# Causal linear attention followed by a routed mixture-of-experts feed-forward layer

A Trainium2 kernel in raw Bass, and a series of changes to it. Each change is traced through the code, then its result is given.

The kernel walks 32 chunks of 128 rows: each is normalised, projected to query, key, value and gate logits, passed through chunked linear attention with a running state in PS[6] and SS, added to the residual and stored to `scr`. The routing code, on VectorE and TensorE, then picks one expert per row and builds row indices `ids` and expert numbers `es` for 39 steps, each of which gathers 128 rows, runs the expert's two matrix products with weights split into fp16 parts, and scatters the result to `out`. Every engine has its own list of instructions and waits, and `do`, unless called with `sig=False`, or `dma` returns a token that names a semaphore and the count its instruction brings it to. Tokens are kept in `tk` by name and chunk; `g` looks one up while the lists are being built and gives None when it has not been recorded yet, and `wait` skips None. Ordering between engines therefore rests on which tokens exist when an instruction is appended.

## The inputs

The reference program's inputs, by name, type and shape:

~~~text
L0_attn_x: float32 [4, 1024, 256]
L0_attn_w_attn: float32 [768, 256]
L0_attn_w_proj: float32 [256, 256]
L0_ffn_gate_w: float32 [8, 256]
L0_ffn_gate_b: float32 [8]
L0_ffn_expert_bias: float32 [8]
L0_ffn_w1: float32 [8, 256, 1024]
L0_ffn_b1: float32 [8, 1024]
L0_ffn_w2: float32 [8, 1024, 256]
L0_ffn_b2: float32 [8, 256]
~~~

## The kernel

This version passes the check below.

~~~python
from contextlib import ExitStack
import concourse.bass as bass
from concourse import mybir
F32 = mybir.dt.float32
F16 = mybir.dt.float16
BF16 = mybir.dt.bfloat16
I32 = mybir.dt.int32
ALU = mybir.AluOpType
ACT = mybir.ActivationFunctionType
X_AX = mybir.AxisListType.X
B, T, D = 4, 1024, 256
NT = B * T
NC = NT // 128
CPB = T // 128
H = 16
E = 8
F = 1024
NS = NT // 128 + E - 1
XSH = 10
C_ID, C_MASK, C_BD, C_HM, C_WT, C_SL, C_T, C_N = (0, 128, 256, 384, 392, 400, 439, 440)
D_RST, D_P, D_C32, D_N = (0, 256, 384, 416)
class Engine:
    def __init__(self, sem):
        self.sem, self.count, self.items, self.seen = sem, 0, [], {}
    def wait(self, *tokens):
        for t in tokens:
            if t is None:
                continue
            sem, v = t
            if self.seen.get(id(sem), 0) < v:
                self.seen[id(sem)] = v
                self.items.append(lambda e, sem=sem, v=v: e.wait_ge(sem, v))
    def do(self, fn, *tokens, sig=True):
        self.wait(*tokens)
        if sig:
            self.count += 1
            self.items.append(lambda e: fn(e).then_inc(self.sem, 1))
            return (self.sem, self.count)
        self.items.append(fn)
        return None
    def dma(self, fn, slot, *tokens):
        self.wait(*tokens)
        slot.count += 16
        self.items.append(lambda e: fn(e).then_inc(slot.sem, 16))
        return (slot.sem, slot.count)
    def run(self, e):
        for f in self.items:
            f(e)
class Slot:
    def __init__(self, sem):
        self.sem, self.count = sem, 0
def program(nc, x, wall, wp, gb, eb, w1, b1, w2, b2, cst, cst2, tri, out):
    ctx = ExitStack()
    with ctx:
        def sb(name, shape, dt):
            return ctx.enter_context(nc.sbuf_tensor(name, shape, dt))
        def sem(name):
            return ctx.enter_context(nc.semaphore(name))
        def slot(name):
            return Slot(sem(name))
        PS = [ctx.enter_context(nc.psum_tensor(f"ps{i}", [128, 512], F32)) for i in range(8)]
        W = sb("W", [128, E * 8192], F16)
        ST = sb("ST", [128, 4096], F32)
        CT = sb("CT", [128, C_N], F32)
        XR = [sb(f"XR{i}", [128, 512], F32) for i in range(3)]
        xT = sb("xT", [128, 2, 128], F32)
        WA = sb("WA", [128, 2, 776], F32)
        WP = sb("WP", [128, 2, 256], F32)
        QK = sb("QK", [128, 512], F32)
        VB = [sb(f"VB{i}", [128, 16 * 128], F32) for i in range(2)]
        qkT = sb("qkT", [128, 4, 128], F32)
        QM = sb("QM", [128, 16, 128], F32)
        SM = sb("SM", [128, 16, 128], F32)
        CU = sb("CU", [128, 2, 128], F32)
        PR = sb("PR", [128, 2, 128], F32)
        RC = sb("RC", [128, 256], F32)
        yT = sb("yT", [128, 2, 128], F32)
        SS = sb("SS", [128, 2, 128], F32)
        L = sb("L", [128, NC, E], F32)
        GBE = sb("GBE", [128, 2, E], F32)
        st6 = sb("st6", [128, 6], F32)
        mv = sb("mv", [128, 2], F32)
        rs = sb("rs", [128, 1], F32)
        nv = sb("nv", [128, 4], F32)
        nvi = sb("nvi", [128, 1], I32)
        tri16 = sb("tri16", [128, 128], BF16)
        one16 = sb("one16", [128, 128], BF16)
        id16 = sb("id16", [128, 128], F16)
        B1 = sb("B1", [128, E, 8], F32)
        B1S = sb("B1S", [128, E * 8], F32)
        MX = sb("MX", [128, E, 2], F32)
        MXA = sb("MXA", [128, E, 2], F32)
        BM = sb("BM", [128, E], F32)
        BMA = sb("BMA", [128, E], F32)
        ea = sb("ea", [128, E, 2], I32)
        eb1 = sb("eb1", [128, E], I32)
        Eh = sb("Eh", [128, E], I32)
        ti = sb("ti", [128, E, 4], I32)
        SC = sb("SC", [128, E, 4], I32)
        TA = sb("TA", [128, E], F32)
        TG = sb("TG", [128, E], F32)
        es = sb("es", [128, NS], I32)
        ids = sb("ids", [128, NS], I32)
        scr = nc.dram_tensor("scr", [NT, 512], F32, kind="Internal").ap()
        outr = out.rearrange("b t d -> (b t) d")
        xr = x.rearrange("b t d -> (b t) d")
        pe, ve, ac, po, sp = (Engine(sem(n)) for n in ("s_pe", "s_ve", "s_ac", "s_po", "s_sp"))
        def cc(a, n, p=128):
            return CT[0:p, a:a + n]
        k_ct, k_wa, k_wp, k_sm = slot("k_ct"), slot("k_wa"), slot("k_wp"), slot("k_sm")
        k_x = [slot(f"k_x{i}") for i in range(3)]
        k_st = slot("k_st")
        k_scr = [slot(f"k_scr{i}") for i in range(3)]
        def load_x(c):
            return sp.dma(lambda e: e.dma_start(XR[c % 3][:, 256:512], xr[c * 128:(c + 1) * 128, :]),
                          k_x[c % 3], *t_free.get(c, ()))
        t_free = {}
        t_x = {}
        t_x[0] = load_x(0)
        t_ct = sp.dma(lambda e: e.dma_start(CT[:, :], cst), k_ct)
        t_wa = sp.dma(lambda e: e.dma_start(WA[:, :, :], wall), k_wa)
        t_x[1] = load_x(1)
        t_gb = sp.dma(lambda e: e.dma_start(GBE[:, 0, :], gb), k_sm)
        t_eb = sp.dma(lambda e: e.dma_start(GBE[:, 1, :], eb), k_sm)
        t_b1 = sp.dma(lambda e: e.dma_start(B1[:, :, :], b1), k_sm)
        t_wp = sp.dma(lambda e: e.dma_start(WP[:, :, :], wp), k_wp)
        z0 = po.do(lambda e: e.memset(VB[0][:, :], 0.0))
        z1 = po.do(lambda e: e.memset(VB[1][:, :], 0.0))
        t_zv = [z0, z1]
        t_one = po.do(lambda e: e.memset(one16[:, :], 1.0))
        t_tr = sp.dma(lambda e: e.dma_start(QM[:, 0, :], tri), slot("k_tri"))
        t_tri = po.do(lambda e: e.tensor_copy(tri16[:, :], QM[:, 0, :]), t_tr)
        t_id16 = po.do(lambda e: e.tensor_copy(id16[:, :], cc(C_ID, 128)), t_ct)
        def load_w(ex, *tokens):
            a = sp.dma(lambda e: e.dma_start(ST[:, 0:2048], w1[ex]), k_st, *tokens)
            b = sp.dma(lambda e: e.dma_start(ST[:, 2048:4096], w2[ex]), k_st)
            return b
        t_st = load_w(0)
        tk = {}
        def g(what, c):
            return tk.get((what, c))
        def stage_norm(c):
            xb = XR[c % 3]
            a = ve.do(lambda e: e.bn_stats(st6[:, :], xb[:, 256:512]), t_x[c])
            a = ve.do(lambda e: e.bn_aggr(mv[:, :], st6[:, :]), a)
            a = ve.do(lambda e: e.tensor_scalar(nv[:, 0:1], mv[:, 1:2], 1e-5, None, ALU.add), a)
            a = ve.do(lambda e: e.tensor_scalar(nvi[:, 0:1], nv[:, 0:1].bitcast(I32), 1, None,
                                                ALU.logical_shift_right), a)
            a = ve.do(lambda e: e.tensor_scalar(rs[:, :].bitcast(I32), nvi[:, 0:1], -1.0, float(0x5f3759df),
                                                ALU.mult, ALU.add), a)
            for _ in range(3):
                a = po.do(lambda e: e.tensor_scalar(nv[:, 1:2], rs[:, :], rs[:, 0:1], nv[:, 0:1],
                                                    ALU.mult, ALU.mult), a)
                a = po.do(lambda e: e.tensor_scalar(nv[:, 2:3], nv[:, 1:2], -0.5, 1.5, ALU.mult, ALU.add), a)
                a = po.do(lambda e: e.tensor_tensor(rs[:, :], rs[:, :], nv[:, 2:3], ALU.mult), a)
            tk["rs", c] = a
        def stage_xn(c):
            xb = XR[c % 3]
            tk["xn", c] = ve.do(lambda e: e.tensor_scalar(
                xb[:, 0:256], xb[:, 256:512], mv[:, 0:1], rs[:, 0:1], ALU.subtract, ALU.mult),
                tk["rs", c])
        def pe_xt(c):
            for k in range(2):
                a = pe.do(lambda e, k=k: e.transpose(PS[7][:, k * 128:(k + 1) * 128],
                                                     XR[c % 3][:, k * 128:(k + 1) * 128], cc(C_ID, 128)),
                          g("xn", c), t_ct, g("res", c - 3), g("xT", c - 1), sig=(k == 1))
            tk["pxT", c] = a
            tk["xT", c] = ac.do(lambda e: e.activation(
                xT[:, :, :], PS[7][:, 0:256].rearrange("p (k n) -> p k n", k=2), ACT.Copy),
                a, g("pvg", c - 1))
        def pe_qk(c):
            for k in range(2):
                a = pe.do(lambda e, k=k: e.matmul(PS[0][:, :], xT[:, k, :], WA[:, k, 0:512],
                                                  start=(k == 0), stop=(k == 1)),
                          t_wa, g("xT", c), g("qk", c - 1), sig=(k == 1))
            tk["pqk", c] = a
            tk["re", c] = ac.do(lambda e: e.activation(QK[:, :], PS[0][:, :], ACT.Relu), a,
                                g("pqT", c - 1), g("pst", c - 1))
            tk["ex", c] = ac.do(lambda e: e.activation(PS[0][:, :], PS[0][:, :], ACT.Exp), tk["re", c])
            tk["qk", c] = ve.do(lambda e: e.scalar_tensor_tensor(
                QK[:, :], PS[0][:, :], 1.0, QK[:, :], ALU.min, ALU.add), tk["ex", c])
        def pe_vg(c):
            for k in range(2):
                a = pe.do(lambda e, k=k: e.matmul(PS[1][:, 0:264], xT[:, k, :], WA[:, k, 512:776],
                                                  start=(k == 0), stop=(k == 1)),
                          g("xT", c), g("lg", c - 1), sig=(k == 1))
            tk["pvg", c] = a
            vb = VB[c % 2]
            for q in range(2):
                dst = vb[:, q * 1024:(q + 1) * 1024]
                dst = bass_diag(dst)
                b = ve.do(lambda e, q=q, dst=dst: e.tensor_copy(
                    dst, PS[1][:, q * 128:(q + 1) * 128].rearrange("p (h e) -> p h e", h=8)),
                    a, t_zv[c % 2], g("ppv", c - 2), g("pst", c - 2))
            tk["v", c] = b
            tk["lg", c] = ve.do(lambda e: e.tensor_tensor(L[:, c, :], PS[1][:, 256:264], GBE[:, 0, :], ALU.add),
                                t_gb, t_b1)
        def bass_diag(ap):
            return ap.rearrange("p (h e) -> p h e", h=8)[:, :, 0:16]
        def pe_tr(c):
            for i in range(4):
                a = pe.do(lambda e, i=i: e.transpose(PS[2][:, i * 128:(i + 1) * 128],
                                                     QK[:, i * 128:(i + 1) * 128], cc(C_ID, 128)),
                          g("qk", c), g("qm0", c - 1), g("qkT", c - 1), sig=(i == 3))
            tk["pqT", c] = a
            tk["qkT", c] = ac.do(lambda e: e.activation(
                qkT[:, :, :], PS[2][:, :].rearrange("p (k n) -> p k n", k=4), ACT.Copy),
                a, g("ppv", c - 1), g("cum", c - 1), g("pr", c - 1))
            qa = qkT[:, 0:1, :].broadcast_to((128, 8, 128))
            hm = cc(C_HM, 8).rearrange("p (h o) -> p h o", o=1).broadcast_to((128, 8, 128))
            tk["qm0", c] = ve.do(lambda e: e.tensor_tensor(QM[:, 0:8, :], qa, hm, ALU.mult),
                                 tk["qkT", c], g("psc", c - 1), t_tri)
            for h in range(8):
                b = ac.do(lambda e, h=h: e.activation(QM[:, 8 + h, :], qkT[:, 1, :], ACT.Copy,
                                                      scale=cc(C_HM + h, 1)), tk["qkT", c], g("psc", c - 1),
                          sig=(h == 7))
            tk["qm1", c] = b
            for q in range(2):
                init = 0.0 if c % CPB == 0 else CL[:, q:q + 1]
                tk["cum", c] = ve.do(lambda e, q=q, init=init: e.tensor_tensor_scan(
                    CU[:, q, :], onef[:, :], qkT[:, 2 + q, :], init, ALU.mult, ALU.add),
                    t_onef, g("cl", c - 1), g("pr", c - 1))
            tk["cl", c] = ve.do(lambda e: e.tensor_copy(CL[:, :], CU[:, :, 127]), tk["cum", c])
            tk["pr", c] = po.do(lambda e: e.tensor_tensor(PR[:, :, :], CU[:, :, :], qkT[:, 0:2, :], ALU.mult),
                                tk["cum", c], tk["qkT", c], g("pden", c - 1))
        def pe_sc(c, i):
            bank = PS[3 + i % 2]
            gr = i // 2
            a = pe.do(lambda e: e.matmul(bank[:, :], qkT[:, 2 + gr, :],
                                         QM[:, 4 * i:4 * i + 4, :].rearrange("p h n -> p (h n)"),
                                         start=True, stop=True),
                      g("qkT", c), g("qm0", c) if gr == 0 else g("qm1", c), t_tri,
                      g("sm", (c, i - 2)) if i >= 2 else g("sm", (c - 1, i + 2)))
            if i == 3:
                tk["psc", c] = a
            msk = CT[:, C_MASK:C_MASK + 128].rearrange("p (o n) -> p o n", o=1).broadcast_to((128, 4, 128))
            tk["sm", (c, i)] = ve.do(lambda e: e.tensor_tensor(
                SM[:, 4 * i:4 * i + 4, :], bank[:, :].rearrange("p (h n) -> p h n", h=4), msk, ALU.mult),
                a, g("ppv", c - 1))
        def pe_pv(c, q):
            first = c % CPB == 0
            vb = VB[c % 2]
            dst = PS[5][:, q * 128:(q + 1) * 128]
            if not first:
                pe.do(lambda e: e.matmul(dst, SS[:, q, :], qkT[:, q, :], start=True, stop=False),
                      g("ss", c - 1), g("y", c - 1), sig=False)
            for h in range(8):
                hh = 8 * q + h
                a = pe.do(lambda e, h=h, hh=hh: e.matmul(
                    dst, vb[:, q * 1024 + h * 112:q * 1024 + h * 112 + 128], SM[:, hh, :],
                    start=(first and h == 0), stop=(h == 7)),
                    g("v", c), g("sm", (c, hh // 4)), g("y", c - 1), sig=(h == 7))
            if q == 1:
                tk["ppv", c] = a
        def pe_den(c):
            a = pe.do(lambda e: e.matmul(PS[5][:, 256:512], cc(C_BD, 128),
                                         PR[:, :, :].rearrange("p q n -> p (q n)"), start=True, stop=True),
                      g("pr", c), g("y", c - 1))
            tk["pden", c] = a
            b = ve.do(lambda e: e.tensor_scalar(RC[:, :], PS[5][:, 256:512], 1e-6, None, ALU.add),
                      a, g("ppv", c))
            b = ve.do(lambda e: e.reciprocal(RC[:, :], RC[:, :]), b)
            tk["y", c] = ve.do(lambda e: e.tensor_tensor(
                yT[:, :, :], PS[5][:, 0:256].rearrange("p (q n) -> p q n", q=2),
                RC[:, :].rearrange("p (q n) -> p q n", q=2), ALU.mult), b, g("ppr", c - 1))
        def pe_state(c):
            if c % CPB == CPB - 1:
                tk["pst", c] = g("ppv", c)
                return
            for q in range(2):
                vd = bass_diag(VB[c % 2][:, q * 1024:(q + 1) * 1024])
                a = pe.do(lambda e, q=q, vd=vd: e.matmul(
                    PS[6][:, q * 128:(q + 1) * 128], QK[:, 256 + q * 128:384 + q * 128], vd,
                    start=(c % CPB == 0 and q == 0), stop=True, skip_group_check=True),
                    g("v", c), g("qk", c), g("ss", c - 1), g("ss", c - 2), sig=(q == 1))
            tk["pst", c] = a
            tk["ss", c] = ve.do(lambda e: e.tensor_tensor(
                SS[:, :, :], PS[6][:, 0:256].rearrange("p (q n) -> p q n", q=2),
                cc(C_BD, 128).rearrange("p (q n) -> p q n", q=1).broadcast_to((128, 2, 128)), ALU.mult), a, g("ppv", c))
        def pe_proj(c):
            for q in range(2):
                a = pe.do(lambda e, q=q: e.matmul(PS[7][:, 256:512], yT[:, q, :], WP[:, q, :],
                                                  start=(q == 0), stop=(q == 1)),
                          t_wp, g("y", c), g("xT", c + 2), sig=(q == 1))
            tk["ppr", c] = a
            xb = XR[c % 3]
            tk["res", c] = ve.do(lambda e: e.tensor_tensor(xb[:, 256:512], xb[:, 256:512],
                                                           PS[7][:, 256:512], ALU.add), a)
            tk["st", c] = sp.dma(lambda e: e.dma_start(scr[c * 128:(c + 1) * 128, :], xb[:, :]),
                                 k_scr[c % 3], tk["res", c])
            t_free[c + 3] = (tk["st", c], g("pxT", c))
            if c + 3 < NC:
                t_x[c + 3] = load_x(c + 3)
        tw = {}
        def weights(c):
            nonlocal t_st
            ex, ph = c // 4, c % 4
            o = ex * 8192
            if ph == 0:
                for i in range(2):
                    a = ve.do(lambda e, i=i: e.tensor_reduce(MX[:, ex, i:i + 1], ST[:, i * 2048:(i + 1) * 2048],
                                                             X_AX, ALU.max, apply_absolute_value=True), t_st)
                tw["max"] = po.do(lambda e: e.partition_all_reduce(
                    MXA[:, ex, :], MX[:, ex, :], 128, bass.bass_isa.ReduceOp.max), a)
            if ph == 1:
                a = ve.do(lambda e: e.tensor_scalar(ea[:, ex, :], MXA[:, ex, :].bitcast(I32), 23, None,
                                                    ALU.logical_shift_right), tw["max"])
                a = ve.do(lambda e: e.tensor_scalar(ea[:, ex, :], ea[:, ex, :], 80, 240, ALU.max, ALU.min), a)
                b = ve.do(lambda e: e.scalar_tensor_tensor(
                    Eh[:, ex:ex + 1], ea[:, ex, 0:1], 9.0, eb1[:, ex:ex + 1], ALU.add, ALU.max), a, t_eb1)
                ve.do(lambda e: e.tensor_scalar(ti[:, ex, 0:2], ea[:, ex, :], -1.0, 268.0, ALU.mult, ALU.add))
                ve.do(lambda e: e.tensor_scalar(ti[:, ex, 2:3], Eh[:, ex:ex + 1], -1.0, 268.0,
                                                ALU.mult, ALU.add), b)
                a = ve.do(lambda e: e.scalar_tensor_tensor(
                    TAi[:, ex, 0:1], ea[:, ex, 0:1], 117.0, Eh[:, ex:ex + 1], ALU.add, ALU.subtract))
                a = ve.do(lambda e: e.scalar_tensor_tensor(
                    TAi[:, ex, 1:2], ea[:, ex, 1:2], -155.0, Eh[:, ex:ex + 1], ALU.add, ALU.add))
                a = ve.do(lambda e: e.tensor_scalar(TAi[:, ex, :], TAi[:, ex, :], 1, 254, ALU.max, ALU.min), a)
                ve.do(lambda e: e.tensor_scalar(SC[:, ex, 0:3], ti[:, ex, 0:3], 23, None,
                                                ALU.logical_shift_left), a)
                a = ve.do(lambda e: e.tensor_scalar(TAs[:, ex, :], TAi[:, ex, :], 23, None,
                                                    ALU.logical_shift_left), a)
                tw["sc"] = ve.do(lambda e: e.tensor_scalar(
                    B1S[:, ex * 8:(ex + 1) * 8], B1[:, ex, :], SC[:, ex, 2:3].bitcast(F32), None, ALU.mult), a)
            if ph in (1, 2):
                i = ph - 1
                src = ST[:, i * 2048:(i + 1) * 2048]
                s = SC[:, ex, i:i + 1].bitcast(F32)
                hi = W[:, o + i * 4096:o + i * 4096 + 2048]
                lo = W[:, o + i * 4096 + 2048:o + i * 4096 + 4096]
                a = ac.do(lambda e: e.activation(hi, src, ACT.Copy, scale=s), tw["sc"])
                a = ve.do(lambda e: e.scalar_tensor_tensor(lo, src, s, hi, ALU.mult, ALU.subtract), a)
                tw["w", ex] = a
            if ph == 2 and ex + 1 < E:
                t_st = load_w(ex + 1, tw["w", ex])
        onef = sb("onef", [128, 128], F32)
        CL = sb("CL", [128, 2], F32)
        TAi = sb("TAi", [128, E, 2], I32)
        TAs = sb("TAs", [128, E, 2], I32)
        t_onef = po.do(lambda e: e.memset(onef[:, :], 1.0))
        a = ve.do(lambda e: e.tensor_reduce(BM[:, :], B1[:, :, :], X_AX, ALU.max, apply_absolute_value=True), t_b1)
        a = po.do(lambda e: e.partition_all_reduce(BMA[:, :], BM[:, :], 128, bass.bass_isa.ReduceOp.max), a)
        a = ve.do(lambda e: e.tensor_scalar(eb1[:, :], BMA[:, :].bitcast(I32), 23, None,
                                            ALU.logical_shift_right), a)
        a = ve.do(lambda e: e.tensor_scalar(eb1[:, :], eb1[:, :], 80, 240, ALU.max, ALU.min), a)
        t_eb1 = ve.do(lambda e: e.tensor_scalar(eb1[:, :], eb1[:, :], 1.0, None, ALU.add), a)
        stage_norm(0)
        stage_xn(0)
        pe_xt(0)
        pe_qk(0)
        pe_vg(0)
        pe_tr(0)
        stage_norm(1)
        stage_xn(1)
        t_x[2] = load_x(2)
        for c in range(NC):
            nxt = c + 1 < NC
            pe_sc(c, 0)
            pe_sc(c, 1)
            if nxt:
                pe_xt(c + 1)
            if c > 0:
                pe_proj(c - 1)
            pe_sc(c, 2)
            pe_state(c) if False else None
            if c + 2 < NC:
                stage_norm(c + 2)
            pe_sc(c, 3)
            pe_pv(c, 0)
            pe_pv(c, 1)
            pe_state(c)
            if nxt:
                pe_qk(c + 1)
            pe_den(c)
            if c + 2 < NC:
                stage_xn(c + 2)
            if nxt:
                pe_vg(c + 1)
                pe_tr(c + 1)
            weights(c)
        pe_proj(NC - 1)
        VA = VB[0]
        R1 = VA[:, 0:256].rearrange("p (c e) -> p c e", e=E)
        R2 = VA[:, 256:512].rearrange("p (c e) -> p c e", e=E)
        O32 = VA[:, 512:768].rearrange("p (c e) -> p c e", e=E)
        TT = VA[:, 768:1024].rearrange("p (e c) -> p e c", e=E)
        PI = VA[:, 1024:1280].rearrange("p (e c) -> p e c", e=E)
        M1 = VA[:, 1280:1312]
        M2 = VA[:, 1312:1344]
        POS = VA[:, 1344:1376]
        POSI = VA[:, 1376:1408].bitcast(I32)
        SLI = VA[:, 1408:1440].bitcast(I32)
        PLI = VA[:, 1440:1472].bitcast(I32)
        NSI = VA[:, 1472:1480].bitcast(I32)
        NSF = VA[:, 1480:1488]
        CSF = VA[:, 1488:1496]
        BAS = VA[:, 1496:1504]
        O16 = VA[:, 1504:1632].bitcast(BF16)
        GE = VB[1][:, 0:NS * 8].rearrange("p (s e) -> p s e", e=8)
        ESF = VB[1][:, 320:320 + NS]
        IDF = VB[1][:, 384:384 + NS]
        EQS = VB[1][:, 512:512 + 32 * NS // 2].bitcast(BF16).rearrange("p (c s) -> p c s", c=32)
        AO = SM[:, :, :].rearrange("p h n -> p (h n)").bitcast(BF16).rearrange("p (c n) -> p c n", c=32)
        BO = QM[:, :, :].rearrange("p h n -> p (h n)").bitcast(BF16)[:, 0:32 * 2 * NS].rearrange(
            "p (c s) -> p c s", c=32)
        wt = cc(C_WT, 8).rearrange("p (o e) -> p o e", o=1).broadcast_to((128, NC, E))
        def bc(ap, n):
            return ap.rearrange("p (c o) -> p c o", o=1).broadcast_to((128, ap.shape[1], n))
        def bm(ap, n):
            return ap.rearrange("p (o c) -> p o c", o=1).broadcast_to((128, n, ap.shape[1]))
        LC = VA[:, 1632:2048]
        t_lc = sp.dma(lambda e: e.dma_start(LC, cst2), slot("k_lc"), g("ppv", NC - 2), g("pst", NC - 2))
        fence = (g("ppv", NC - 1), g("y", NC - 1), g("lg", NC - 1), g("pst", NC - 1))
        a = ve.do(lambda e: e.tensor_tensor(R1, L[:, :, :], bm(GBE[:, 1, :], NC), ALU.add), *fence)
        a = ve.do(lambda e: e.tensor_reduce(M1, R1, X_AX, ALU.max), a)
        a = ve.do(lambda e: e.tensor_tensor(R2, R1, bc(M1, E), ALU.is_equal), a)
        a = ve.do(lambda e: e.tensor_tensor(R2, R2, wt, ALU.mult), a)
        a = ve.do(lambda e: e.tensor_reduce(M2, R2, X_AX, ALU.max), a)
        a = ve.do(lambda e: e.tensor_tensor(O32, bc(M2, E), wt, ALU.is_equal), a)
        a = ve.do(lambda e: e.tensor_copy(O16, VA[:, 512:768]), a)
        pe.do(lambda e: e.matmul(PS[0][:, 0:256], tri16[:, :], O16, start=True, stop=True), a, t_tri, sig=False)
        b = pe.do(lambda e: e.matmul(PS[0][:, 256:512], one16[:, :], O16, start=True, stop=True), t_one)
        a = ve.do(lambda e: e.tensor_copy(TT, PS[0][:, 256:512].rearrange("p (c e) -> p e c", e=E)), b)
        a = ve.do(lambda e: e.tensor_tensor_scan(VA[:, 1024:1280], LC[:, D_RST:D_RST + 256], VA[:, 768:1024], 0.0,
                                                 ALU.mult, ALU.add), a, t_lc)
        a = ve.do(lambda e: e.tensor_scalar(NSI, PI[:, :, NC - 1], 127.0, None, ALU.add), a)
        a = ve.do(lambda e: e.tensor_scalar(NSI, NSI, 7, None, ALU.logical_shift_right), a)
        a = ve.do(lambda e: e.tensor_copy(NSF, NSI), a)
        a = ve.do(lambda e: e.tensor_tensor_scan(CSF, onef[:, 0:8], NSF, 0.0, ALU.mult, ALU.add), a)
        a = ve.do(lambda e: e.tensor_tensor(BAS, CSF, NSF, ALU.subtract), a)
        a = ve.do(lambda e: e.tensor_scalar(BAS, BAS, 128.0, None, ALU.mult), a)
        b = ve.do(lambda e: e.tensor_tensor(GE, bc(cc(C_SL, NS), 8), bm(CSF, NS), ALU.is_ge), a)
        b = ve.do(lambda e: e.tensor_reduce(ESF, GE[:, :, 0:7], X_AX, ALU.add), b)
        t_es = ve.do(lambda e: e.tensor_copy(es[:, :], ESF), b)
        a = ve.do(lambda e: e.tensor_tensor(PI, PI, TT, ALU.subtract))
        a = ve.do(lambda e: e.tensor_tensor(PI, PI, bc(BAS, NC), ALU.add), a)
        a = ve.do(lambda e: e.tensor_tensor(R1, PS[0][:, 0:256].rearrange("p (c e) -> p c e", e=E),
                                            VA[:, 1024:1280].rearrange("p (e c) -> p c e", e=E), ALU.add), a)
        a = ve.do(lambda e: e.tensor_tensor(R1, R1, O32, ALU.mult), a)
        a = ve.do(lambda e: e.tensor_reduce(POS, R1, X_AX, ALU.add), a)
        a = ve.do(lambda e: e.tensor_copy(POSI, POS), a)
        ve.do(lambda e: e.tensor_scalar(SLI, POSI, 7, None, ALU.logical_shift_right), a)
        a = ve.do(lambda e: e.tensor_scalar(PLI, POSI, 127, None, ALU.bitwise_and), a)
        a = ve.do(lambda e: e.tensor_copy(M1, SLI), a)
        a = ve.do(lambda e: e.tensor_copy(M2, PLI), a)
        a = ve.do(lambda e: e.tensor_tensor(EQS, bm(cc(C_SL, NS), NC), bc(M1, NS), ALU.is_equal), a)
        a1 = ve.do(lambda e: e.tensor_tensor(AO, bm(LC[:, D_P:D_P + 128], NC), bc(M2, 128), ALU.is_equal),
                   g("psc", NC - 1))
        ve.do(lambda e: e.tensor_scalar(BO[:, :, 0:NS], EQS, cc(C_T, 1), None, ALU.mult), a)
        a = ve.do(lambda e: e.tensor_tensor(BO[:, :, NS:2 * NS], EQS, bc(LC[:, D_C32:D_C32 + 32], NS), ALU.mult), a)
        for c in range(NC):
            b = pe.do(lambda e, c=c: e.matmul(PS[1][:, 0:2 * NS], AO[:, c, :], BO[:, c, :],
                                              start=(c == 0), stop=(c == NC - 1)), a, sig=(c == NC - 1))
        a = ve.do(lambda e: e.tensor_scalar(IDF, PS[1][:, NS:2 * NS], 128.0, 4096.0, ALU.mult, ALU.add), b)
        a = ve.do(lambda e: e.tensor_tensor(IDF, IDF, PS[1][:, 0:NS], ALU.add), a)
        t_ids = ve.do(lambda e: e.tensor_copy(ids[:, :], IDF), a)
        NG = 3
        Qf = QM[:, :, :].rearrange("p h n -> p (h n)")
        Sf = SM[:, :, :].rearrange("p h n -> p (h n)")
        XG = [Qf[:, i * 512:(i + 1) * 512] for i in range(3)]
        X16 = [Sf[:, i * 256:(i + 1) * 256].bitcast(F16) for i in range(2)]
        XT16 = [Sf[:, 512 + i * 256:768 + i * 256].bitcast(F16) for i in range(2)]
        OUT = [Sf[:, 1024 + i * 256:1280 + i * 256] for i in range(3)]
        RB = [VB[1][:, i * 256:(i + 1) * 256] for i in range(3)]
        H32 = [ST[:, i * 1024:(i + 1) * 1024] for i in range(2)]
        HH = [ST[:, 2048 + i * 512:2560 + i * 512].bitcast(F16) for i in range(2)]
        HL = [ST[:, 3072 + i * 512:3584 + i * 512].bitcast(F16) for i in range(2)]
        B2 = VB[0]
        k_b2 = slot("k_b2")
        k_g = [slot(f"k_g{i}") for i in range(3)]
        k_o = [slot(f"k_o{i}") for i in range(3)]
        t_b2 = sp.dma(lambda e: e.dma_start(B2[:, :], b2), k_b2, t_ids)
        t_z = []
        for i in range(3):
            t_z.append(ve.do(lambda e, i=i: e.memset(XG[i], 0.0), b))
        t_w = tw["w", E - 1]
        reg = {}
        scr_done = tuple(g("st", c) for c in range(NC - 3, NC))
        def gather(s):
            tk["g", s] = po.dma(lambda e: e.indirect_dma_start(
                XG[s % NG], None, scr, bass.IndirectOffsetOnAxis(ids[:, s:s + 1], 0),
                bounds_check=NT - 1, oob_is_err=False), k_g[s % NG],
                t_ids, t_z[s % NG], *scr_done, g("xs", s - NG), g("rb", s - NG))
        def split_x(s):
            xg, x16 = XG[s % NG], X16[s % 2]
            a = ac.do(lambda e: e.activation(x16[:, 0:256], xg[:, 0:256], ACT.Copy, scale=float(2 ** XSH)),
                      g("g", s), g("ptx", s - 2))
            tk["xs", s] = ve.do(lambda e: e.scalar_tensor_tensor(
                x16[:, 256:512], xg[:, 0:256], float(2 ** XSH), x16[:, 0:256], ALU.mult, ALU.subtract), a)
            def addb(e):
                r = e.value_load(es[0:1, s:s + 1], min_val=0, max_val=E - 1)
                reg["ve"] = r
                return e.tensor_tensor(RB[s % 3], xg[:, 256:512], B2[:, bass.ds(r * 256, 256)], ALU.add)
            tk["rb", s] = ve.do(addb, t_b2, t_es, g("g", s), g("o", s - 3))
        def pe_tx(s):
            pt = PS[6][:, 0:256].bitcast(F16)
            for i in range(4):
                a = pe.do(lambda e, i=i: e.transpose(pt[:, i * 128:(i + 1) * 128],
                                                     X16[s % 2][:, i * 128:(i + 1) * 128], id16[:, :]),
                          t_id16, g("xs", s), g("tx", s - 1), sig=(i == 3))
            tk["ptx", s] = a
            tk["tx", s] = ac.do(lambda e: e.activation(XT16[s % 2], pt, ACT.Copy), a, g("pg1", s - 2))
        def pe_g1(s):
            xt = XT16[s % 2]
            def first(e):
                r = e.value_load(es[0:1, s:s + 1], min_val=0, max_val=E - 1)
                reg["pe", s] = r * 8192
            pe.wait(t_es)
            pe.items.append(first)
            ac.wait(t_es)
            def loada(e):
                reg["ac", s] = e.value_load(es[0:1, s:s + 1], min_val=0, max_val=E - 1)
            ac.items.append(loada)
            for f in range(8):
                bank = PS[2 * (s % 2) + f // 4]
                dst = bank[:, (f % 4) * 128:(f % 4 + 1) * 128]
                n = 0
                for k in range(2):
                    for wl, xl in ((0, 0), (0, 1), (1, 0)):
                        n += 1
                        off = wl * 2048 + k * 1024 + f * 128
                        a = pe.do(lambda e, off=off, xl=xl, k=k, n=n, dst=dst: e.matmul(
                            dst, W[:, bass.ds(reg["pe", s] + off, 128)],
                            xt[:, xl * 256 + k * 128:xl * 256 + (k + 1) * 128], start=(n == 1), stop=(n == 6)),
                            g("tx", s), t_w, g("hr", (s - 2, 7)) if f // 4 else g("hr", (s - 2, 3)),
                            sig=(n == 6 and f % 4 == 3))
                if f % 4 == 3:
                    for ff in range(f - 3, f + 1):
                        src = bank[:, (ff % 4) * 128:(ff % 4 + 1) * 128]
                        tk["hr", (s, ff)] = ac.do(lambda e, ff=ff, src=src: e.activation(
                            H32[s % 2][:, ff * 128:(ff + 1) * 128], src, ACT.Relu,
                            bias=B1S[:, bass.ds(reg["ac", s] * 8 + ff, 1)],
                            scale=TAs[:, :, 0][:, bass.ds(reg["ac", s], 1)].bitcast(F32)),
                            a, g("hl", (s - 2, f // 4)), sig=(ff % 4 == 3))
                    q = f // 4
                    sl = slice(q * 512, (q + 1) * 512)
                    t = ve.do(lambda e, sl=sl: e.tensor_copy(HH[s % 2][:, sl], H32[s % 2][:, sl]),
                              tk["hr", (s, f)], g("pg2", s - 2))
                    tk["hl", (s, q)] = ve.do(lambda e, sl=sl: e.tensor_tensor(
                        HL[s % 2][:, sl], H32[s % 2][:, sl], HH[s % 2][:, sl], ALU.subtract), t)
            tk["pg1", s] = a
        def pe_g2(s):
            bank = PS[4 + s % 2]
            n = 0
            for f in range(8):
                for hl, wl in ((0, 0), (0, 1), (1, 0)):
                    n += 1
                    off = 4096 + wl * 2048 + f * 256
                    src = (HL if hl else HH)[s % 2][:, f * 128:(f + 1) * 128]
                    a = pe.do(lambda e, off=off, src=src, n=n: e.matmul(
                        bank[:, 0:256], src, W[:, bass.ds(reg["pe", s] + off, 256)],
                        start=(n == 1), stop=(n == 24)),
                        g("hl", (s, f // 4)), g("o", s - 2), sig=(n == 24))
            tk["pg2", s] = a
            def last(e):
                r = e.value_load(es[0:1, s:s + 1], min_val=0, max_val=E - 1)
                return e.scalar_tensor_tensor(
                    OUT[s % 3], bank[:, 0:256], TAs[:, :, 1][:, bass.ds(r, 1)].bitcast(F32), RB[s % 3],
                    ALU.mult, ALU.add)
            tk["o", s] = ve.do(last, a, g("rb", s), g("sc", s - 3))
            tk["sc", s] = po.dma(lambda e: e.indirect_dma_start(
                outr, bass.IndirectOffsetOnAxis(ids[:, s:s + 1], 0), OUT[s % 3], None,
                bounds_check=NT - 1, oob_is_err=False), k_o[s % 3], tk["o", s])
        gather(0)
        gather(1)
        split_x(0)
        pe_tx(0)
        gather(2)
        pe_g1(0)
        split_x(1)
        pe_tx(1)
        for s in range(NS):
            if s + 1 < NS:
                pe_g1(s + 1)
            if s + 3 < NS:
                gather(s + 3)
            if s + 2 < NS:
                split_x(s + 2)
                pe_tx(s + 2)
            pe_g2(s)
        po.wait(*(g("sc", s) for s in range(NS - 3, NS)))
        block = ctx.enter_context(nc.Block())
        block.tensor(pe.run)
        block.vector(ve.run)
        block.scalar(ac.run)
        block.gpsimd(po.run)
        block.sync(sp.run)
def kernel(**inputs):
    import numpy as np
    import concourse.bacc as _bacc
    from concourse import mybir as _mybir
    from concourse.bass_utils import run_bass_kernel_spmd as _run
    p = "L0_ffn_"
    x = np.ascontiguousarray(inputs["L0_attn_x"])
    wall = np.concatenate([inputs["L0_attn_w_attn"], inputs[p + "gate_w"]], 0)
    wall = np.ascontiguousarray(wall.T.reshape(2, 128, 776).transpose(1, 0, 2))
    wp = np.ascontiguousarray(np.asarray(inputs["L0_attn_w_proj"]).T.reshape(2, 128, 256).transpose(1, 0, 2))
    gb = np.ascontiguousarray(np.broadcast_to(np.asarray(inputs[p + "gate_b"])[None], (128, E)))
    eb = np.ascontiguousarray(np.broadcast_to(np.asarray(inputs[p + "expert_bias"])[None], (128, E)))
    w1 = np.ascontiguousarray(np.asarray(inputs[p + "w1"]).reshape(E, 2, 128, F).transpose(0, 2, 1, 3)
                              .reshape(E, 128, 2048))
    w2 = np.ascontiguousarray(np.asarray(inputs[p + "w2"]).reshape(E, 8, 128, D).transpose(0, 2, 1, 3)
                              .reshape(E, 128, 2048))
    b1 = np.ascontiguousarray(np.asarray(inputs[p + "b1"]).reshape(E, 8, 128).transpose(2, 0, 1))
    b2 = np.ascontiguousarray(np.broadcast_to(np.asarray(inputs[p + "b2"]).reshape(1, E * D), (128, E * D)))
    i = np.arange(128)
    cst = np.zeros((128, C_N), np.float32)
    cst[:, C_ID:C_ID + 128] = np.eye(128)
    cst[:, C_MASK:C_MASK + 128] = i[None, :] >= i[:, None]
    bd = (i[:, None] // 16) == (i[None, :] // 16)
    cst[:, C_BD:C_BD + 128] = bd
    cst[:, C_HM:C_HM + 8] = (i[:, None] // 16) == np.arange(8)[None]
    cst[:, C_WT:C_WT + 8] = 8 - np.arange(8)[None]
    cst[:, C_SL:C_SL + NS] = np.arange(NS)[None]
    cst2 = np.zeros((128, D_N), np.float32)
    cst2[:, D_P:D_P + 128] = i[None]
    cst2[:, D_C32:D_C32 + 32] = np.arange(32)[None] - 32
    cst2[:, D_RST:D_RST + 256] = (np.arange(256) % 32 != 0)[None]
    tri = (i[:, None] < i[None, :]).astype(np.float32)
    cst[:, C_T] = i
    nc = _bacc.Bacc("TRN2", target_bir_lowering=False, num_devices=1)
    arrays, args = {}, []
    for name, a in (("x", x), ("wall", wall), ("wp", wp), ("gb", gb), ("eb", eb), ("w1", w1), ("b1", b1),
                    ("w2", w2), ("b2", b2), ("cst", cst), ("cst2", cst2), ("tri", tri)):
        arrays[f"in_{name}"] = a
        args.append(nc.dram_tensor(f"in_{name}", a.shape, _mybir.dt.from_np(a.dtype), kind="ExternalInput").ap())
    args.append(nc.dram_tensor("out_0", (B, T, D), _mybir.dt.float32, kind="ExternalOutput").ap())
    program(nc, *args)
    r = _run(nc, [arrays], core_ids=[0])
    return r.results[0]["out_0"]
~~~

## The check

Each version is built for the chip and then run in the instruction-level simulator with its race detector on. The run must end, and the outputs must be finite and agree with the reference within bounds. A version can fail by a data race (a PSUM bank conflict among them), a semaphore race, a deadlock, NaN or inf, wrong values, a read of memory that it has not written, or a refusal by the build. The simulator fills memory that was never written with NaN and refuses most reads of bytes that still belong to an earlier tile.

## Change 1, to the kernel above

~~~diff
--- before.py
+++ after.py
@@ -163,7 +163,7 @@
             for k in range(2):
                 a = pe.do(lambda e, k=k: e.transpose(PS[7][:, k * 128:(k + 1) * 128],
                                                      XR[c % 3][:, k * 128:(k + 1) * 128], cc(C_ID, 128)),
-                          g("xn", c), t_ct, g("res", c - 3), g("xT", c - 1), sig=(k == 1))
+                          g("xn", c), t_ct, g("res", c - 2), g("xT", c - 1), sig=(k == 1))
             tk["pxT", c] = a
             tk["xT", c] = ac.do(lambda e: e.activation(
                 xT[:, :, :], PS[7][:, 0:256].rearrange("p (k n) -> p k n", k=2), ACT.Copy),
@@ -265,7 +265,6 @@
                 RC[:, :].rearrange("p (q n) -> p q n", q=2), ALU.mult), b, g("ppr", c - 1))
         def pe_state(c):
             if c % CPB == CPB - 1:
-                tk["pst", c] = g("ppv", c)
                 return
             for q in range(2):
                 vd = bass_diag(VB[c % 2][:, q * 1024:(q + 1) * 1024])
@@ -274,6 +273,10 @@
                     start=(c % CPB == 0 and q == 0), stop=True, skip_group_check=True),
                     g("v", c), g("qk", c), g("ss", c - 1), g("ss", c - 2), sig=(q == 1))
             tk["pst", c] = a
+        def ss_copy(c):
+            if c % CPB == CPB - 1:
+                return
+            a = g("pst", c)
             tk["ss", c] = ve.do(lambda e: e.tensor_tensor(
                 SS[:, :, :], PS[6][:, 0:256].rearrange("p (q n) -> p q n", q=2),
                 cc(C_BD, 128).rearrange("p (q n) -> p q n", q=1).broadcast_to((128, 2, 128)), ALU.mult), a, g("ppv", c))
@@ -281,7 +284,7 @@
             for q in range(2):
                 a = pe.do(lambda e, q=q: e.matmul(PS[7][:, 256:512], yT[:, q, :], WP[:, q, :],
                                                   start=(q == 0), stop=(q == 1)),
-                          t_wp, g("y", c), g("xT", c + 2), sig=(q == 1))
+                          t_wp, g("y", c), g("xT", c + 1), sig=(q == 1))
             tk["ppr", c] = a
             xb = XR[c % 3]
             tk["res", c] = ve.do(lambda e: e.tensor_tensor(xb[:, 256:512], xb[:, 256:512],
@@ -355,28 +358,29 @@
         t_x[2] = load_x(2)
         for c in range(NC):
             nxt = c + 1 < NC
+            if nxt and c > 0:
+                stage_xn(c + 1)
             pe_sc(c, 0)
             pe_sc(c, 1)
-            if nxt:
-                pe_xt(c + 1)
             if c > 0:
                 pe_proj(c - 1)
             pe_sc(c, 2)
-            pe_state(c) if False else None
+            pe_sc(c, 3)
+            pe_state(c)
+            if nxt:
+                pe_xt(c + 1)
+            pe_pv(c, 0)
+            if nxt:
+                pe_qk(c + 1)
+            pe_pv(c, 1)
+            ss_copy(c)
+            pe_den(c)
+            if nxt:
+                pe_tr(c + 1)
+            if nxt:
+                pe_vg(c + 1)
             if c + 2 < NC:
                 stage_norm(c + 2)
-            pe_sc(c, 3)
-            pe_pv(c, 0)
-            pe_pv(c, 1)
-            pe_state(c)
-            if nxt:
-                pe_qk(c + 1)
-            pe_den(c)
-            if c + 2 < NC:
-                stage_xn(c + 2)
-            if nxt:
-                pe_vg(c + 1)
-                pe_tr(c + 1)
             weights(c)
         pe_proj(NC - 1)
         VA = VB[0]
~~~

The change reorders the chunk loop, moves the copy from PS[6] to SS into ss_copy after pe_pv, drops the "pst" token of each batch's last chunk, and shifts the "res" and "xT" waits by one chunk. Two things are to be checked: whether PE writes PS[7] only after the latest res and xT reads of it, and whether SS is overwritten only after both halves of pe_pv(c) have read it.

In trip c the loop calls `pe_proj(c - 1)` and later `pe_xt(c + 1)`, so PE writes PS[7] in the order xt(1), proj(0), xt(2), proj(1). Called for chunk c - 1, `g("xT", c + 1)` names the copy of chunk c, the newest one. `pe_xt(c + 1)` asks for `res` of c - 1, just recorded, and the next projection follows that wait. For proj(31) no `xT` of 32 exists, but proj(30) waited for `xT` of 31, and `y` of 31 is a later VectorE count than `res` of 30. The Trainium skill's page "PSUM — Partial Sum Buffer" calls that queue strict FIFO. Each write follows both reads.

Both `pe_pv(c, 0)` and `pe_pv(c, 1)` read SS, and the second records `ppv`. `ss_copy(c)` is called after them, so its `g("ppv", c)` finds that token; the same page has matmuls completing in program order. SS is overwritten after both halves.

A batch's last chunk runs no state matmul, so `pqT` and `ppv` cover its QK and VB reads. `pe_den(c)` precedes `pe_tr(c + 1)`, so PR's `pden` wait is found.

Verdict: it passes the check.

Result: the version passed the check.

## Change 2, on top of change 1

~~~diff
--- before.py
+++ after.py
@@ -458,10 +458,10 @@
         a = ve.do(lambda e: e.tensor_scalar(IDF, PS[1][:, NS:2 * NS], 128.0, 4096.0, ALU.mult, ALU.add), b)
         a = ve.do(lambda e: e.tensor_tensor(IDF, IDF, PS[1][:, 0:NS], ALU.add), a)
         t_ids = ve.do(lambda e: e.tensor_copy(ids[:, :], IDF), a)
-        NG = 3
+        NG = 4
         Qf = QM[:, :, :].rearrange("p h n -> p (h n)")
         Sf = SM[:, :, :].rearrange("p h n -> p (h n)")
-        XG = [Qf[:, i * 512:(i + 1) * 512] for i in range(3)]
+        XG = [Qf[:, i * 512:(i + 1) * 512] for i in range(4)]
         X16 = [Sf[:, i * 256:(i + 1) * 256].bitcast(F16) for i in range(2)]
         XT16 = [Sf[:, 512 + i * 256:768 + i * 256].bitcast(F16) for i in range(2)]
         OUT = [Sf[:, 1024 + i * 256:1280 + i * 256] for i in range(3)]
@@ -471,11 +471,11 @@
         HL = [ST[:, 3072 + i * 512:3584 + i * 512].bitcast(F16) for i in range(2)]
         B2 = VB[0]
         k_b2 = slot("k_b2")
-        k_g = [slot(f"k_g{i}") for i in range(3)]
+        k_g = [slot(f"k_g{i}") for i in range(4)]
         k_o = [slot(f"k_o{i}") for i in range(3)]
         t_b2 = sp.dma(lambda e: e.dma_start(B2[:, :], b2), k_b2, t_ids)
         t_z = []
-        for i in range(3):
+        for i in range(4):
             t_z.append(ve.do(lambda e, i=i: e.memset(XG[i], 0.0), b))
         t_w = tw["w", E - 1]
         reg = {}
@@ -567,19 +567,20 @@
                 bounds_check=NT - 1, oob_is_err=False), k_o[s % 3], tk["o", s])
         gather(0)
         gather(1)
+        gather(2)
         split_x(0)
         pe_tx(0)
-        gather(2)
+        split_x(1)
         pe_g1(0)
-        split_x(1)
         pe_tx(1)
         for s in range(NS):
-            if s + 1 < NS:
-                pe_g1(s + 1)
             if s + 3 < NS:
                 gather(s + 3)
             if s + 2 < NS:
                 split_x(s + 2)
+            if s + 1 < NS:
+                pe_g1(s + 1)
+            if s + 2 < NS:
                 pe_tx(s + 2)
             pe_g2(s)
         po.wait(*(g("sc", s) for s in range(NS - 3, NS)))
~~~

The change raises NG from three to four, with a fourth XG tile, semaphore and memset, and issues each gather and split_x ahead of the neighbouring pe_g1. Two things are to be checked: whether XG[s % NG] is refilled only after both the xs and rb reads of its earlier step, and whether split_x(s + 2) waits on nothing that sits behind it in an engine's queue.

QM holds 16 × 128 = 2048 floats per partition, so the fourth tile is columns 1536:2048, and its memset waits for `b`, the last routing matmul. In trip s `gather(s + 3)` fills the tile that step s - 1 used. It asks for `xs` and `rb` of s + 3 - 4 = s - 1, and `split_x(s - 1)` was built in trip s - 3 or, for steps 0 and 1, in the prologue. The `xs` instruction itself waits for the ScalarE copy `a`, so its token covers the ScalarE and the VectorE read; `rb` covers `addb`. Gathers 0 to 3 wait on their own `t_z` entry. No tile is refilled while a read is outstanding.

`split_x(s + 2)` asks for gather s + 2, for `ptx` of s and for `o` of s - 1. These come from trip s - 1, trip s - 2 and trip s - 1, or from the prologue; `t_b2` and `t_es` are older. Each instruction was appended before the split. `pe_g1(s + 1)`, now behind it, needs `tx` of s + 1, also already appended. Waits and queue predecessors all point backwards in build order, so none can close a circle.

Verdict: it passes the check.

Result: the version passed the check.

## Change 3, on top of change 2

~~~diff
--- before.py
+++ after.py
@@ -567,20 +567,19 @@
                 bounds_check=NT - 1, oob_is_err=False), k_o[s % 3], tk["o", s])
         gather(0)
         gather(1)
-        gather(2)
         split_x(0)
         pe_tx(0)
+        gather(2)
+        pe_g1(0)
         split_x(1)
-        pe_g1(0)
         pe_tx(1)
         for s in range(NS):
+            if s + 1 < NS:
+                pe_g1(s + 1)
             if s + 3 < NS:
                 gather(s + 3)
             if s + 2 < NS:
                 split_x(s + 2)
-            if s + 1 < NS:
-                pe_g1(s + 1)
-            if s + 2 < NS:
                 pe_tx(s + 2)
             pe_g2(s)
         po.wait(*(g("sc", s) for s in range(NS - 3, NS)))
~~~

The change keeps NG at four and puts pe_g1(s + 1) back ahead of gather(s + 3) and split_x(s + 2), with gather(2) and split_x(1) moved later in the prologue. Two things are to be checked: whether gather(s) finds the tokens of both reads of XG[s % NG] already recorded, and whether the waits of split_x and pe_g1 form no cycle across the engine queues.

`gather(s + 3)` in trip s writes XG[(s + 3) % 4], the tile of step s - 1, and asks for `xs` and `rb` of s - 1. `split_x(s - 1)` is appended in trip s - 3, and `split_x(0)` and `split_x(1)` stand in the prologue. So gather(4), in trip 1, finds the tokens of step 0, and gather(5), in trip 2, those of step 1. gather(3) has no earlier user and waits for `t_z[3]`. `xs` follows the ScalarE read through `a`, and `rb` follows `addb`, so all reads of the tile precede its refill.

`pe_g1(s + 1)` waits for `tx` of s + 1, appended in trip s - 1 or the prologue, and for `hr` of s - 1; its ScalarE and VectorE parts wait for `hl` and `pg2` of s - 1. `split_x(s + 2)` now sits behind those parts in the ScalarE and VectorE lists and waits for gather s + 2, `ptx` of s and `o` of s - 1. Every one of these was appended before its waiter. With waits and queue predecessors both pointing to earlier appended instructions, the lists contain no cycle and every step can drain.

Verdict: it passes the check.

Result: the version passed the check.
